# A change to a kernel

A Trainium2 kernel in raw Bass. Each change is traced through the code before it is run; then its result is given, and at the end why.

## The inputs

From the reference program:

~~~python
kernel_name = 'mk_cond_seq_d2_seqx_r2_caf0f7'
~~~

The reference program's inputs, by name, type and shape:

~~~text
x: float32 [16, 512, 512]
cond_2048: float32 [16, 1024]
mask_BxS_ff1: float32 [16, 512]
mask_BxSx1_fk1: float32 [16, 512, 1]
L0_cond_norm_w: float32 [512]
L0_cond_norm_b: float32 [512]
L0_cond_q_w: float32 [512, 512]
L0_cond_q_b: float32 [512]
L0_cond_k_w: float32 [512, 512]
L0_cond_k_b: float32 [512]
L0_cond_v_w: float32 [512, 512]
L0_cond_v_b: float32 [512]
L0_cond_emb_w: float32 [1024, 1024]
L0_cond_emb_b: float32 [1024]
L0_cond_sb_norm_w: float32 [512]
L0_cond_sb_norm_b: float32 [512]
L0_cond_out_w: float32 [512, 512]
L0_cond_out_b: float32 [512]
L1_cond_ln_w: float32 [512]
L1_cond_ln_b: float32 [512]
L1_cond_Wq: float32 [512, 512]
L1_cond_bq: float32 [512]
L1_cond_Wk: float32 [512, 512]
L1_cond_bk: float32 [512]
L1_cond_Wv: float32 [512, 512]
L1_cond_bv: float32 [512]
L1_cond_W_emb: float32 [1024, 1024]
L1_cond_b_emb: float32 [1024]
L1_cond_ln2_w: float32 [512]
L1_cond_ln2_b: float32 [512]
L1_cond_W_out: float32 [512, 512]
L1_cond_b_out: float32 [512]
~~~

## The kernel

This version passes the check below. Parts that the changes do not touch are left out, as marked.

~~~python
from contextlib import ExitStack
import concourse.bass as bass
from concourse import mybir
F32 = mybir.dt.float32
F32R = mybir.dt.float32r
ALU = mybir.AluOpType
ACT = mybir.ActivationFunctionType
AXX = mybir.AxisListType.X
P = 128
T = 512
D = 512
TT = T // P
# ... lines 13 to 33 left out
def high_of_weight(act, raw, row_scale, hi, hi_done, src=lambda w: w, dst=lambda w: w):
    for kt in range(KT):
        if row_scale is None:
            act.activation(dst(hi[:, kt, :]), src(raw[:, kt, :]), ACT.Copy).then_inc(hi_done, 1)
        else:
            act.activation(dst(hi[:, kt, :]), src(raw[:, kt, :]), ACT.Copy, scale=row_scale[:, kt:kt + 1]
                           ).then_inc(hi_done, 1)
def low_of_weight(dve, raw, row_scale, hi, lo, hi_done, lo_done, src=lambda w: w, dst=lambda w: w):
    for kt in range(KT):
# ... lines 43 to 46 left out
        else:
            last = dve.scalar_tensor_tensor(out=dst(lo[:, kt, :]), in0=src(raw[:, kt, :]),
                                            scalar=row_scale[:, kt:kt + 1], in1=high,
                                            op0=ALU.mult, op1=ALU.subtract)
# ... lines 51 to 53 left out
        def sb(name, shape):
            return ctx.enter_context(nc.sbuf_tensor(name, shape, F32))
# ... lines 56 to 59 left out
        self.cols = sb("b_cols", [P, B_ROWS])
        self.eb = [self.cols[:, 16 * i:16 * i + 8] for i in range(2)]
        self.n2w = [self.cols[:, 16 * i + 8:16 * i + 12] for i in range(2)]
        self.n2b = [self.cols[:, 16 * i + 12:16 * i + 16] for i in range(2)]
        self.lnw, self.lnb, self.k_b = (self.cols[:, 32 + 4 * i:36 + 4 * i] for i in range(3))
def attention_phase(nc, shared, x, mask, mask1, norm_w, norm_b, q_w, q_b, k_w, k_b, v_w, v_b, cond, films, b_vectors,
                    yT_dram, sums_dram, mb_dram, mb1_dram):
    B = x.shape[0]
    with ExitStack() as ctx:
        def sb(name, shape, dt=F32):
            return ctx.enter_context(nc.sbuf_tensor(name, shape, dt))
        def bank(name):
            return ctx.enter_context(nc.psum_tensor(name, [P, 512], F32))
        def sem(name):
            return ctx.enter_context(nc.semaphore(name))
        w_hi = {n: sb(f"w{n}_hi", [P, KT, D], F32R) for n in "qkv"}
        w_lo = {n: sb(f"w{n}_lo", [P, KT, D], F32R) for n in "qkv"}
        q_stack = sb("q_stack", [P, NG, HG, T], F32R)
        k_stack = sb("k_stack", [P, NG, HG, T], F32R)
        probs = sb("probs", [P, TT, HG, T])
        probs_sum = sb("probs_sum", [P, HG, T])
        xT_hi = sb("xT_hi", [P, KT, T], F32R)
        xT_lo = sb("xT_lo", [P, KT, T], F32R)
        v_sb = sb("v_sb", [P, TT, D])
        x_sb = sb("x_sb", [P, TT, D])
        stage = {n: sb(f"{n}_stage", [P, 2, T], F32R) for n in "qk"}
        y_stage = sb("y_stage", [P, 2, T])
        sums_stage = sb("sums_stage", [P, T])
        negmax = sb("negmax", [P, SLOTS])
        shift = sb("shift", [SLOTS, 2, P], F32R)
        ident = shared.ident
        head_sel = sb("head_sel", [P, NG, DH0])
        small_rows = sb("small_rows", [2 * KT, P])
        small_cols = sb("small_cols", [P, 2 * KT])
        nw, nb = (small_cols[:, KT * i:KT * (i + 1)] for i in range(2))
        bias_cols = sb("bias_cols", [P, 2, NG])
        bias = {n: bias_cols[:, i, :] for i, n in enumerate("qk")}
        v_bias = sb("v_bias", [P, D])
        mask_col = sb("mask_col", [P, TT, B])
        raw_bias = probs_sum[:, 0:2, :]
        full_bias = probs_sum[:, 2:4, :]
        emb = [[part.rearrange("p c n -> p (c n)").rearrange("p (c n) -> p c n", c=2)
                for part in (x_sb[:, :, :], probs[:, 0, :, :], probs[:, 1, :, :], last)]
               for last in (v_sb[:, :, :], probs[:, 2, :, :])]
        cond_rows = v_sb[0:B, 0:2, :].rearrange("p a n -> p (a n)")
        b_rows = v_sb[0:B_ROWS, 2, 0:P]
        ones = y_stage[0:2, 0, :]
        condT = sb("condT", [P, CT, DH0])
        row_sel = sb("row_sel", [P, B])
        film_rows = raw_bias
        film_c = sb("film_c", [P, 2, KT, B])
        w_raw = {n: probs[:, i, :, :] for i, n in enumerate("qkv")}
        mb_full = probs[0:B, 3, 0, :]
        mb1_full = y_stage[0:B, 1, :]
        mask_full = sums_stage[0:B, :]
        mb = probs[0:B, 3, 1:3, :]
        nb_rep = probs[:, 3, 3, :].rearrange("p (k c) -> p k c", k=KT)
        stats = sb("stats", [P, TT, 6])
# ... lines 118 to 123 stand in the diff
        y_bank = bank("y_bank")
        sums_bank = bank("sums_bank")
        work_bank = [bank(f"work_bank{i}") for i in range(2)]
        ident_zero, ident_done = sem("ident_zero"), sem("ident_done")
        norm_in, bias_in, mask_in = sem("norm_in"), sem("bias_in"), sem("mask_in")
        cond_in, b_rows_in, emb_in = sem("cond_in"), sem("b_rows_in"), sem("emb_in")
        cond_act, cond_turned, condT_done = sem("cond_act"), sem("cond_turned"), sem("condT_done")
        film_full, film_copied, row_sel_done = sem("film_full"), sem("film_copied"), sem("row_sel_done")
        film_made, film_step = sem("film_made"), sem("film_step")
        ones_set, ones_in, head_sel_zero = sem("ones_set"), sem("ones_in"), sem("head_sel_zero")
        w_in = {n: sem(f"w{n}_in") for n in "qkv"}
        cols_made, cols_done = sem("cols_made"), sem("cols_done")
        nb_rep_done = sem("nb_rep_done")
        w_hi_done, w_split = {n: sem(f"w{n}_hi_done") for n in "qkv"}, sem("w_split")
        bias_made, bias_full, v_bias_done = sem("bias_made"), sem("bias_full"), sem("v_bias_done")
        bias_turned, bias_done = sem("bias_turned"), sem("bias_done")
# ... lines 140 to 145 stand in the diff
        shift_hi, shift_in = sem("shift_hi"), [sem(f"shift_in{g}") for g in range(NG)]
        max_full, max_done = sem("max_full"), sem("max_done")
        exp_full, exp_done = sem("exp_full"), sem("exp_done")
        probs_added, pv_done = sem("probs_added"), sem("pv_done")
        v_done, v_added = sem("v_done"), sem("v_added")
        y_read, y_stored = sem("y_read"), [sem(f"y_stored{i}") for i in range(2)]
        sums_full, sums_read, sums_stored = sem("sums_full"), sem("sums_read"), sem("sums_stored")
        def uses_of(g, last):
            u = []
            if not last or g < NG - 2:
                u += ["q", "k"]
            if g == 0:
                u += ["v2"]
            if g == 1 and not last:
                u += [f"x{tt}" for tt in range(TT - 1)]
            if g == NG - 1 and not last:
                u += ["v0"]
            if not last or g < NG - 1:
                u += ["m"]
            if g == 1 and not last:
                u += [f"x{TT - 1}"]
            if g == 0:
                u += ["v3"]
            if g == NG - 1 and not last:
                u += ["v1"]
            return u
# ... lines 172 to 178 stand in the diff
            return range(min(k * 3 // 2, SLOTS), min((k + 1) * 3 // 2, SLOTS))
        def exp_of(b, g, k):
            if k >= LAG:
                return b, g, k - LAG
            return (b, g - 1, k - LAG + SLOTS) if g else (b - 1, NG - 1, k - LAG + SLOTS)
        def use(b, g, what, last=False):
            n = len(FIRST_USES) + sum(len(uses_of(h, last)) for h in range(g)) + uses_of(g, last).index(what)
            return n, b * USES + n
        def step_of(b, g):
            return b * NG + g
        HIGHS = 2 * NG + TT
        def high_count(b, g, i):
            return TT + 4 + HIGHS * b + (2 * g + (TT if g > 1 else 0)) + i + 1
        STACK_DMAS = 2 * 3 + 1
        HIGH_ROWS = {"q": (0, 2), "k": (0, 1)}
        LOW_ROW = {"q": 1, "k": 2}
        def stack_rows(n, row, g):
            dst = {"q": q_stack, "k": k_stack}[n]
            return dst[DH0 * row:DH0 * row + DH0, g, :, :].bitcast(F32)
        order = {n: dict(src=by_head, dst=as_by_head) if n in "qk" else {} for n in "qkv"}
        def add_probs(eng, s, mt, first=False):
            eng.wait_ge(exp_done, SLOTS * s + HG * (mt + 1))
            if mt == 1:
                if not first:
                    eng.wait_ge(sums_full, s)
                so_far = probs[:, 0, :, :]
            else:
                eng.wait_ge(probs_added, (TT - 1) * s + mt - 1)
                so_far = probs_sum[:, :, :]
            eng.tensor_tensor(probs_sum[:, :, :], so_far, probs[:, mt, :, :], ALU.add
                               ).then_inc(probs_added, 1)
        block = ctx.enter_context(nc.Block())
        @block.sync
        def _(sp):
            sp.dma_start(x_sb[:, :, :], x[0].rearrange("(t p) d -> p t d", p=P)).then_inc(x_in, DMA)
            for i, src in enumerate((norm_w, norm_b)):
                sp.dma_start(small_rows[KT * i:KT * (i + 1), :], src.rearrange("(t p) -> t p", p=P)
                             ).then_inc(norm_in, DMA)
            def load_weight(n, w):
                sp.dma_start(w_raw[n], w.rearrange("(t p) n -> p t n", p=P)).then_inc(w_in[n], DMA)
            def load_emb(i, part):
                sp.dma_start(emb[i][part], films[i][part * 2 * P:(part + 1) * 2 * P, :]
                             .rearrange("(c p) n -> p c n", p=P)).then_inc(emb_in, DMA)
            load_weight("q", q_w)
            sp.dma_start(mask_full, mask).then_inc(mask_in, DMA)
            sp.dma_start(mb1_full, mask1).then_inc(mask_in, DMA)
            load_weight("k", k_w)
            sp.dma_start(cond_rows, cond).then_inc(cond_in, DMA)
            for dst, src in ((raw_bias[:, 0, :], q_b), (raw_bias[:, 1, :], k_b), (v_bias[:, :], v_b)):
                sp.dma_start(dst, src.partition_broadcast(P)).then_inc(bias_in, DMA)
            load_weight("v", v_w)
            at = 0
            for v in b_vectors:
                n = v.shape[0] // P
                sp.dma_start(b_rows[at:at + n, :], v.rearrange("(t p) -> t p", p=P)).then_inc(b_rows_in, DMA)
                at += n
            sp.wait_ge(mb_step, 6)
            sp.dma_start(mb_dram, mb).then_inc(mb_stored, DMA)
            sp.dma_start(mb1_dram, mb1_full).then_inc(mb_stored, DMA)
# ... lines 238 to 269 left out
            for part in range(4):
                load_emb(1, part)
            shift_rows(0, 0, FIRST_USES.index("m") + 1)
            def step(b, g, last=False, first=False):
                if not last or g < NG - 2:
                    s_b, s_g = (b, g + 2) if g + 2 < NG else (b + 1, g + 2 - NG)
                    if not (first and g + 2 < NG):
                        sp.wait_ge(exp_full, SLOTS * (step_of(b, g) - 1))
                    mask_rows(s_b, s_g)
                if not last or g < NG - 2:
                    sp.wait_ge(work_read, use(b, g, "q", last)[1] + 1)
                    stack_low("q", s_g)
                if not last or g < NG - 2:
                    sp.wait_ge(work_read, use(b, g, "k", last)[1] + 1)
                    stack_low("k", s_g)
                if not (first and g == 0):
                    store_y(b, g - 1) if g else store_y(b - 1, NG - 1)
                if g == 0 and not first:
                    store_sums(b - 1)
                if not last or g < NG - 1:
                    n_b, n_g = (b, g + 1) if g + 1 < NG else (b + 1, 0)
                    shift_rows(n_b, n_g, use(b, g, "m", last)[1] + 1)
                if g == 2 and not last and not (type(b) is int and b + 2 >= B):
                    sp.wait_ge(work_full, use(b, 1, f"x{TT - 1}")[1] + 1)
                    load_x(b + 2)
            def load_x(b):
                sp.dma_start(x_sb[:, :, :], x[b].rearrange("(t p) d -> p t d", p=P)).then_inc(x_in, DMA)
            def store_y(b, g):
                sp.wait_ge(y_read, step_of(b, g) + 1)
                sp.dma_start(yT_dram[b].rearrange("(j g l) t -> g j l t", j=HG, g=NG)[g], y_stage[:, g % 2, :]).then_inc(y_stored[g % 2], DMA)
            def store_sums(b):
                sp.wait_ge(sums_read, b + 1)
                for j in range(HG):
                    sp.dma_start(sums_dram[b][NG * j:NG * j + NG, :], sums_stage[DH0 * j:DH0 * j + NG, :]
                                 ).then_inc(sums_stored, DMA)
            sp.wait_ge(film_full, 2)
            load_x(1)
            for g in range(NG):
                step(0, g, first=True)
            with sp.Fori(1, B - 2) as b:
                for g in range(NG):
                    step(b, g)
            for g in range(NG):
                step(B - 2, g)
            for g in range(NG):
                step(B - 1, g, last=True)
            store_y(B - 1, NG - 1)
            store_sums(B - 1)
            for i in range(2):
                sp.wait_ge(y_stored[i], DMA * B * NG // 2)
            sp.wait_ge(sums_stored, DMA * HG * B)
        @block.gpsimd
        def _(pool):
            pool.memset(minus_half[:, :], -0.5).then_inc(ident_zero, 1)
            pool.memset(ident[:, :], 0.0).then_inc(ident_zero, 1)
            pool.wait_ge(ident_zero, 2)
            pool.affine_select(out=ident[:, :], in_=ident[:, :], compare_op=ALU.not_equal, fill=1.0,
                               base=0, pattern=[[-1, P]], channel_multiplier=1).then_inc(ident_done, 1)
# ... lines 328 to 337 stand in the diff
                    return
                add_probs(pool, s, 1, first)
                add_probs(pool, s, 2)
                if g == 0 and not last:
                    inverse_deviation(b + 1)
                add_probs(pool, s, 3)
            inverse_deviation(0)
            for g in range(NG):
                step(0, g, first=(g == 0))
            with pool.Fori(1, B - 1) as b:
                for g in range(NG):
                    step(b, g)
            for g in range(NG):
                step(B - 1, g, last=True)
        @block.tensor
        def _(pe):
            def three_passes(out, lhs, rhs):
                n = 0
                for kt in range(KT):
                    for a, c in ((0, 0), (0, 1), (1, 0)):
                        last = pe.matmul(out, lhs(a, kt), rhs(c, kt), start=(n == 0), stop=(n == 3 * KT - 1))
                        n += 1
                return last
            wq_parts = {n: (w_hi[n], w_lo[n]) for n in "qkv"}
            xT = (xT_hi, xT_lo)
            def take_bank(n):
                static, number = n
                if static >= 2:
                    pe.wait_ge(work_read, number - 1)
                return work_bank[static % 2][:, :]
            def project_quarter(what, g, out, kt, first, stop):
                for i, (a, c) in enumerate(((0, 0), (0, 1), (1, 0))):
                    if what in "qk":
                        lhs, rhs = wq_parts[what][a][:, kt, g * P:(g + 1) * P], xT[c][:, kt, :]
                    else:
                        lhs, rhs = xT[c][:, kt, g * P:(g + 1) * P], wq_parts["v"][a][:, kt, :]
                    last = pe.matmul(out, lhs, rhs, start=(first and i == 0), stop=(stop and i == 2))
                if stop:
                    last.then_inc(work_full, 1)
            def transpose_x(tt, number):
                out = take_bank(number)
                for kt in range(KT):
                    last = pe.transpose(out[:, kt * P:(kt + 1) * P], x_sb[:, tt, kt * P:(kt + 1) * P], ident[:, :])
                last.then_inc(work_full, 1)
            def max_scores(b, g, m, first=False):
                j, nt = m // TT, m % TT
                if m == 0:
                    pe.wait_ge(stack_in[g], DMA * STACK_DMAS * (b + 1))
                if not (first and m < 2):
                    pe.wait_ge(max_done, SLOTS * step_of(b, g) + m - 1)
                pe.matmul(max_bank[m % 2][:, :], q_stack[0:ROWS_MAX, g, j, nt * P:(nt + 1) * P],
                          k_stack[0:ROWS_MAX, g, j, :], start=True, stop=True).then_inc(max_full, 1)
            def transpose_max(b, g, number):
                out = take_bank(number)
                pe.wait_ge(max_done, SLOTS * (step_of(b, g) + 1))
                pe.transpose(out[0:SLOTS, 0:P], negmax[:, :], ident[:, :]).then_inc(work_full, 1)
            def exp_scores(b, g, k, first=False):
                mt, j = k // HG, k % HG
# ... lines 396 to 456 left out
            for tt in range(TT):
                pe.wait_ge(xhat_done, tt + 1)
# ... lines 459 to 501 left out
                exp_scores(b, g, e, first)
                before = (b, g - 1) if g else (b - 1, NG - 1)
                if e == 6 and not first:
                    weigh_values(*before, 2)
                    weigh_values(*before, 3)
                    sum_probs(*before)
                if e == 8:
                    weigh_values(b, g, 0)
                    weigh_values(b, g, 1)
            def step(b, g, last=False, first=False):
                banks = {}
                has_next = not last or g < NG - 1
                n_b, n_g = (b, g + 1) if g + 1 < NG else (b + 1, 0)
                for k in range(SLOTS):
                    if not (first and g == 0 and k < LAG):
                        exp_slot(*exp_of(b, g, k), first and g == 0)
                    if first and g == 0 and k == LAG:
                        film_columns(1)
                    if has_next:
                        for m in maxima(k)[:1]:
                            max_scores(n_b, n_g, m)
                        if k == MAX_TURN:
                            transpose_max(n_b, n_g, use(b, g, "m", last))
                    for name, slots in QUARTERS.items():
                        if name in "qk":
                            if last and g >= NG - 2:
                                continue
                            what, tile, u = name, (g + 2) % NG, name
                        elif g == 0 or (g == NG - 1 and not last):
                            tile = (2 if g == 0 else 0) + (name == "v'")
                            what, u = "v", f"v{tile}"
                        else:
                            continue
                        for kt in range(KT):
                            if slots[kt] != k:
                                continue
                            if name == "q" and kt == 0 and g == 2:
                                pe.wait_ge(work_read, use(b, 1, f"x{TT - 1}")[1] + 1)
                            if kt == 0:
                                banks[name] = take_bank(use(b, g, u, last))
                            project_quarter(what, tile, banks[name], kt, kt == 0, kt == KT - 1)
                    if g == 1 and not last and k in X_TURNS:
                        tt = X_TURNS.index(k)
                        pe.wait_ge(xhat_done, TT * (b + 1) + tt + 1)
                        transpose_x(tt, use(b, 1, f"x{tt}"))
                    if has_next:
                        for m in maxima(k)[1:]:
                            max_scores(n_b, n_g, m)
            for g in range(NG):
                step(0, g, first=True)
            with pe.Fori(1, B - 1) as b:
                for g in range(NG):
                    step(b, g)
            for g in range(NG):
                step(B - 1, g, last=True)
            for e in range(SLOTS - LAG, SLOTS):
                exp_slot(B - 1, NG - 1, e)
            weigh_values(B - 1, NG - 1, 2)
            weigh_values(B - 1, NG - 1, 3)
# ... lines 561 to 566 stand in the diff
                               work_bank[count % 2][:, :].rearrange("p (k t) -> p k t", k=KT),
                               ACT.Copy).then_inc(hi_done, 1)
            def high_of(what, g, number, count):
                act.wait_ge(work_full, number + 1)
                act.activation(stage[what][:, 0, :], work_bank[count % 2][:, :], ACT.Identity,
                               bias=bias[what][:, g:g + 1]).then_inc(hi_done, 1)
            def stack_high(what, g, highs):
                act.wait_ge(hi_done, highs)
                for row in HIGH_ROWS[what]:
                    act.dma_start(stack_rows(what, row, g), stage[what][:, 0, :].bitcast(F32)).then_inc(stack_in[g], DMA)
            def mask_value(b, mt, number):
                act.wait_ge(work_read, number + 1)
                act.activation(v_sb[:, mt, :], v_sb[:, mt, :], ACT.Copy, scale=mask_scale(b, mt)
                               ).then_inc(v_done, 1)
            def mask_scale(b, mt):
                return mask_col[:, mt, bass.ds(b, 1)]
            def exp(b, g, k, first=False):
                mt, j = k // HG, k % HG
                s = step_of(b, g)
                act.wait_ge(exp_full, SLOTS * s + k + 1)
                if j == 0 and not first:
                    act.wait_ge(pv_done, TT * (s - 1) + mt + 1)
                    act.wait_ge(probs_added, (TT - 1) * (s - 1) + max(mt, 1))
                act.activation(probs[:, mt, j, :], exp_bank[k % 2][:, :], ACT.Exp).then_inc(exp_done, 1)
            def copy_y(b, g):
                s = step_of(b, g)
                act.wait_ge(pv_done, TT * (s + 1))
                if not (type(b) is int and b == 0 and g < 2):
                    act.wait_ge(y_stored[g % 2], DMA * (b * (NG // 2) + g // 2))
                act.activation(y_stage[:, g % 2, :], y_bank[:, :], ACT.Copy).then_inc(y_read, 1)
            def copy_sums(b):
                act.wait_ge(sums_full, NG * (b + 1))
                if not (type(b) is int and b == 0):
                    act.wait_ge(sums_stored, DMA * HG * b)
                act.activation(sums_stage[:, :], sums_bank[:, :], ACT.Copy).then_inc(sums_read, 1)
            def high_of_w(n):
                act.wait_ge(w_in[n], DMA)
                high_of_weight(act, w_raw[n], nw, w_hi[n], w_hi_done[n], **order[n])
            def copy_film(i):
                act.wait_ge(film_full, i + 1)
                for half, src in enumerate((sums_bank, y_bank)):
                    act.activation(film_rows[:, half, :], src[:, :], ACT.Copy).then_inc(film_copied, 1)
            act.wait_ge(cond_in, DMA)
            act.activation(cond_rows, cond_rows, ACT.Silu).then_inc(cond_act, 1)
            act.wait_ge(cols_done, 1)
            high_of_w("q")
            for tt in range(TT):
                high_of_x(tt, tt, tt)
            high_of_w("k")
            act.wait_ge(bias_done, 2)
            n = TT
            for g in range(2):
                for what in "qk":
                    if g == 1:
                        act.wait_ge(stack_in[0], DMA * STACK_DMAS)
                    high_of(what, g, n, n)
                    n += 1
                    stack_high(what, g, n)
            copy_film(0)
            high_of_w("v")
            act.wait_ge(cols_done, 2)
            mask_value(0, 0, n + 1)
            mask_value(0, 1, n + 2)
            copy_film(1)
            def exp_slot(b, g, e, first=False):
                exp(b, g, e, first)
                if e == 6 and not first:
                    copy_y(*((b, g - 1) if g else (b - 1, NG - 1)))
                if e == 8 and g == 0 and not first:
                    copy_sums(b - 1)
            def step(b, g, last=False, first=False):
                for k in range(SLOTS):
                    if not (first and g == 0 and k < LAG):
                        exp_slot(*exp_of(b, g, k), first and g == 0)
                    for what in "qk":
                        if k == QUARTERS[what][-1] and (not last or g < NG - 2):
                            p_b, p_g = (b, g + 1) if g + 1 < NG else (b + 1, 0)
                            act.wait_ge(stack_in[p_g], DMA * STACK_DMAS * (p_b + 1))
# ... lines 645 to 650 stand in the diff
                        high_of_x(tt, number, static)
                    if k == 12 and (g == 0 or (g == NG - 1 and not last)):
                        mt = 2 if g == 0 else 0
                        mask_value(b if g == 0 else b + 1, mt, use(b, g, f"v{mt}", last)[1])
                if g == 0 or (g == NG - 1 and not last):
                    mt = 3 if g == 0 else 1
                    mask_value(b if g == 0 else b + 1, mt, use(b, g, f"v{mt}", last)[1])
            for g in range(NG):
                step(0, g, first=True)
            with act.Fori(1, B - 1) as b:
                for g in range(NG):
                    step(b, g)
            for g in range(NG):
                step(B - 1, g, last=True)
            for e in range(SLOTS - LAG, SLOTS):
                exp_slot(B - 1, NG - 1, e)
            copy_y(B - 1, NG - 1)
            copy_sums(B - 1)
        @block.vector
        def _(dve):
            def statistics_of_x(b):
                dve.wait_ge(x_in, DMA * (b + 1))
                for tt in range(TT):
                    last = dve.bn_stats(stats[:, tt, :], x_sb[:, tt, :])
                last.then_inc(ln_stats, 1)
                dve.wait_ge(ln_stats, 2 * b + 1)
                dve.memset(var_eps[:, :], EPS)
                for tt in range(TT):
                    last = dve.bn_aggr(mv[:, tt, :], stats[:, tt, :])
                last.then_inc(ln_stats, 1)
            def normalise_x(b, tiles):
                dve.wait_ge(rstd_done, b + 1)
                for tt in tiles:
                    dve.tensor_scalar(x_sb[:, tt, :], x_sb[:, tt, :], mv[:, tt, 0:1], rstd[:, tt:tt + 1],
                                      ALU.subtract, ALU.mult).then_inc(xhat_done, 1)
            def low_of_x(tt, static, hi_count):
                dve.wait_ge(hi_done, hi_count)
                cols = slice(tt * P, (tt + 1) * P)
                dve.tensor_tensor(xT_lo[:, :, cols], work_bank[static % 2][:, :].rearrange("p (k t) -> p k t", k=KT),
                                  xT_hi[:, :, cols].bitcast(F32), ALU.subtract).then_inc(work_read, 1)
            def low_of(what, g, static, hi_count):
                dve.wait_ge(hi_done, hi_count)
                dve.scalar_tensor_tensor(out=stage[what][:, 1, :], in0=work_bank[static % 2][:, :],
                                         scalar=bias[what][:, g:g + 1], in1=stage[what][:, 0, :].bitcast(F32),
                                         op0=ALU.add, op1=ALU.subtract).then_inc(work_read, 1)
            def add_value_bias(b, mt, static, number):
                dve.wait_ge(work_full, number + 1)
                if not (type(b) is int and b == 0):
                    dve.wait_ge(pv_done, TT * (step_of(b, 0) - 1) + mt + 1)
                dve.tensor_tensor(v_sb[:, mt, :], work_bank[static % 2][:, :], v_bias[:, :], ALU.add
                                  ).then_inc(work_read, 1)
            def maximum(b, g, m):
                dve.wait_ge(max_full, SLOTS * step_of(b, g) + m + 1)
                dve.tensor_reduce(negmax[:, m:m + 1], max_bank[m % 2][:, :], AXX, ALU.max, negate=True
                                  ).then_inc(max_done, 1)
            def split_shift(b, g, static, number):
                s = step_of(b, g)
                dve.wait_ge(work_full, number + 1)
                if not (type(s) is int and s == 0):
# ... lines 710 to 726 left out
            normalise_x(0, range(TT))
# ... lines 728 to 732 left out
            dve.tensor_scalar(mb_full, mask_full, -1.0, 1.0, ALU.mult, ALU.add).then_inc(mb_step, 1)
            dve.tensor_scalar(mb1_full, mb1_full, -1.0, 1.0, ALU.mult, ALU.add).then_inc(mb_step, 1)
            dve.wait_ge(mb_step, 2)
            dve.tensor_scalar(mb_full, mb_full, -BIG, None, ALU.mult).then_inc(mb_step, 1)
            dve.tensor_scalar(mb1_full, mb1_full, -BIG, None, ALU.mult).then_inc(mb_step, 1)
# ... lines 738 to 759 left out
            dve.tensor_reduce(row_sel[:, :], ident[:, :].rearrange("p (j b) -> p b j", j=HG)[:, 0:B, :], AXX, ALU.add
                              ).then_inc(row_sel_done, 1)
            low_of_w("k")
            copy_bias(0)
            add_bias(1)
            copy_bias(1)
            dve.wait_ge(bias_done, 2)
            n = TT
            for what in "qk":
                low_of(what, 0, n, n + 1)
                n += 1
            dve.wait_ge(cols_made, 3)
            dve.tensor_copy(shared.cols[:, :], max_bank[0][:, 0:B_ROWS]).then_inc(cols_done, 1)
            def by_row(column):
                return column.unsqueeze(2).broadcast_to([P, KT, B])
            film_a, film_b = shared.film_a, shared.film_b
            def add_film_bias(i):
                dve.wait_ge(film_made, i + 1)
                e = (exp_bank[1], sums_bank)[i][:, 0:2 * KT * B].rearrange("p (c b) -> p c b", b=B)
                dve.tensor_tensor(film_a[i][:, :, :], e[:, 0:KT, :], by_row(shared.eb[i][:, 0:KT]), ALU.add)
                dve.tensor_tensor(film_b[i][:, :, :], e[:, KT:2 * KT, :], by_row(shared.eb[i][:, KT:2 * KT]), ALU.add
                                  ).then_inc(film_step, 1)
            for what in "qk":
                low_of(what, 1, n, n + 1)
                n += 1
            n -= 1
            for m in range(SLOTS):
                maximum(0, 0, m)
                if m == 6:
                    low_of_w("v")
                if m == 10:
                    dve.wait_ge(bias_made, 3)
                    dve.tensor_tensor(v_bias[:, :], y_bank[:, :], v_bias[:, :], ALU.add).then_inc(v_bias_done, 1)
            dve.wait_ge(cols_done, 3)
            add_film_bias(0)
            split_shift(0, 0, n + 1, n + 1)
            dve.wait_ge(v_bias_done, 1)
            add_value_bias(0, 0, n + 2, n + 2)
            add_value_bias(0, 1, n + 3, n + 3)
            def finish_film():
                add_film_bias(1)
                dve.wait_ge(film_step, 2)
                for i in range(2):
                    dve.tensor_scalar(film_a[i][:, :, :], film_a[i][:, :, :], 1.0, None, ALU.add).then_inc(film_step, 1)
                dve.wait_ge(film_step, 4)
                for i in range(2):
                    dve.tensor_tensor(film_c[:, i, :, :], film_a[i][:, :, :], by_row(shared.n2b[i]), ALU.mult
                                      ).then_inc(film_step, 1)
                dve.wait_ge(film_step, 6)
                for i in range(2):
                    dve.tensor_tensor(film_a[i][:, :, :], film_a[i][:, :, :], by_row(shared.n2w[i]), ALU.mult)
                    dve.tensor_tensor(film_b[i][:, :, :], film_b[i][:, :, :], film_c[:, i, :, :], ALU.add)
            def step(b, g, last=False):
                has_next = not last or g < NG - 1
                n_b, n_g = (b, g + 1) if g + 1 < NG else (b + 1, 0)
                for k in range(SLOTS):
                    if has_next:
                        for m in maxima(k):
                            maximum(n_b, n_g, m)
# ... lines 819 to 826 stand in the diff
                    if k == 11 and (g == 0 or (g == NG - 1 and not last)):
                        mt = 2 if g == 0 else 0
                        add_value_bias(b if g == 0 else b + 1, mt, *use(b, g, f"v{mt}", last))
                    if has_next and k == MAX_TURN:
                        split_shift(n_b, n_g, *use(b, g, "m", last))
                    if g == 0 and not last and k == 13:
                        statistics_of_x(b + 1)
                        if type(b) is int and b == 0:
                            finish_film()
                if g == 0 or (g == NG - 1 and not last):
                    mt = 3 if g == 0 else 1
                    add_value_bias(b if g == 0 else b + 1, mt, *use(b, g, f"v{mt}", last))
            for g in range(NG):
                step(0, g)
            with dve.Fori(1, B - 1) as b:
                for g in range(NG):
                    step(b, g)
            for g in range(NG):
                step(B - 1, g, last=True)
            for mt in range(1, TT):
                add_probs(dve, step_of(B - 1, NG - 1), mt)
def projection_phase(nc, shared, x, out0_w, out0_b, q_w, q_b, k_w, v_w, v_b, out1_w, out1_b, yT_dram, sums_dram,
                     mb_dram, out):
    B = x.shape[0]
    SILUS = KT - 1
    with ExitStack() as ctx:
        def sb(name, shape, dt=F32):
            return ctx.enter_context(nc.sbuf_tensor(name, shape, dt))
        def sem(name):
            return ctx.enter_context(nc.semaphore(name))
        WEIGHTS = ("out0", "q", "k", "v", "out1")
        w_hi = {n: sb(f"b_w{n}_hi", [P, KT, D], F32R) for n in WEIGHTS}
        w_lo = {n: sb(f"b_w{n}_lo", [P, KT, D], F32R) for n in WEIGHTS}
        area0 = sb("area0", [P, 4, TT * D])
        area1 = sb("area1", [P, 4, TT * D])
        def tiles(area, i):
            return area[:, i, :].rearrange("p (t n) -> p t n", t=TT)
        yT_sb, x_sb, yn, x1hat = (tiles(area0, i) for i in range(4))
        ekT, ek, v_sb, q_sb = (tiles(area1, i) for i in range(4))
        eqT = ekT
        w_raw = {n: tiles(area1, i) for i, n in enumerate(("k", "out1", "v", "q"))}
        result = sb("result", [P, TT, D])
        w_raw["out0"] = result[:, :, :]
        silu = sb("silu", [P, SILUS, T])
        sT_hi = sb("sT_hi", [P, KT, T], F32R)
        sT_lo = sb("sT_lo", [P, KT, T], F32R)
        x1T_hi = sb("x1T_hi", [P, KT, T], F32R)
        x1T_lo = sb("x1T_lo", [P, KT, T], F32R)
        sums_sb = sb("b_sums", [H0, T])
        mask_bias = sb("mask_bias", [P, T])
        rows = {n: sb(f"row_{n}", [P, D]) for n in ("out0", "q", "v", "out1")}
        att_bd = sb("att_bd", [P, KT, P])
        lnb_rep = att_bd
        ident, film_a, film_b, mask_col = shared.ident, shared.film_a, shared.film_b, shared.mask1_col
        k_bias = sb("b_k_bias", [P, NG])
        stats = sb("b_stats", [P, TT, 6])
        mv = {n: sb(f"mv_{n}", [P, TT, 2]) for n in ("y0", "x1", "y1")}
        var_eps = {n: sb(f"var_eps_{n}", [P, TT]) for n in ("y0", "x1", "y1")}
        rstd = {n: sb(f"rstd_{n}", [P, TT]) for n in ("y0", "x1", "y1")}
# ... lines 886 to 892 left out
        RING = 6
# ... lines 894 to 907 left out
        rstd_done = {n: sem(f"rstd_done_{n}") for n in ("y0", "x1", "y1")}
# ... lines 909 to 930 left out
                n = len(order_of("last")) + TILES * "LM".index(what) + tile
# ... lines 932 to 952 left out
        def _(sp):
# ... lines 954 to 956 left out
            def load_x(b, tt):
                sp.dma_start(x_sb[:, tt, :], x[b][tt * P:(tt + 1) * P, :]).then_inc(x_in[tt], DMA)
# ... lines 959 to 1153 left out
        def _(act):
            def silus(kind, b, what, film, row, count, tiles=range(KT)):
                for kt in tiles:
# ... lines 1157 to 1162 left out
                    act.activation(silu[:, kt % SILUS, :], bank(u), ACT.Silu, scale=film_columns(film_a[film], kt, row),
                                   bias=film_columns(film_b[film], kt, row)).then_inc(bank_read[u[0] % RING], 1)
# ... lines 1165 to 1179 left out
            def iteration(kind, b):
                for g in range(NG):
# ... lines 1182 to 1184 left out
                    act.activation(ekT[:, g, :], ekT[:, g, :], ACT.Exp, bias=kmax[:, g:g + 1],
# ... lines 1186 to 1188 left out
                for tt in range(TT):
                    wait_read(act, kind, b, "V", tt)
                    act.activation(v_sb[:, tt, :], v_sb[:, tt, :], ACT.Copy, scale=mask_col[:, tt, bass.ds(b, 1)]
# ... lines 1192 to 1207 left out
        def _(pool):
            def inverse_deviation(n, row):
                pool.wait_ge(ln_step[n], 3 * (row + 1))
                pool.tensor_tensor(rstd[n][:, :], var_eps[n][:, :], minus_half[:, :], ALU.pow).then_inc(rstd_done[n], 1)
# ... lines 1212 to 1216 left out
            def bias_x(row):
                for tt in range(TT):
                    pool.wait_ge(x_in[tt], DMA * (row + 1))
                    pool.tensor_tensor(x_sb[:, tt, :], x_sb[:, tt, :], rows["out0"][:, :], ALU.add).then_inc(x_biased, 1)
            def bias_result(row, tiles):
                for tt in tiles:
# ... lines 1223 to 1225 left out
                    pool.tensor_tensor(result[:, tt, :], x_sb[:, tt, :], rows["out1"][:, :], ALU.add
# ... lines 1227 to 1262 left out
        def _(dve):
# ... lines 1264 to 1267 left out
            def statistics(n, row, src, write, written):
# ... lines 1269 to 1277 left out
                for tt in range(TT):
                    last = dve.bn_aggr(mv[n][:, tt, :], stats[:, tt, :])
                last.then_inc(ln_step[n], 1)
                dve.wait_ge(ln_step[n], 3 * row + 2)
                dve.tensor_tensor(var_eps[n][:, :], mv[n][:, :, 1], var_eps[n][:, :], ALU.add).then_inc(ln_step[n], 1)
            def normalise(n, row, src, dst):
                dve.wait_ge(rstd_done[n], row + 1)
                for tt in range(TT):
                    dve.tensor_scalar(dst[:, tt, :], src[:, tt, :], mv[n][:, tt, 0:1], rstd[n][:, tt:tt + 1],
                                      ALU.subtract, ALU.mult).then_inc(hat_done[n], 1)
            def normalised_heads(kind, b, what, rec, split, order, n, row):
                def write(tt):
                    u = use(kind, b, what, tt)
                    full(u)
                    dve.tensor_tensor(yn[:, tt, :].rearrange(split, **order), bank(u).rearrange(split, **order),
                                      rec(tt), ALU.mult).then_inc(read(u), 1)
# ... lines 1294 to 1311 left out
            def C(kind, b, row):
                def write(tt):
# ... lines 1314 to 1316 left out
                    dve.tensor_tensor(x_sb[:, tt, :], bank(u), x_sb[:, tt, :], ALU.add).then_inc(read(u), 1)
                statistics("x1", row, x_sb, write, lambda tt: wait_read(dve, kind, b, "C", tt))
# ... lines 1319 to 1361 left out
            normalise("x1", 0, x_sb, x1hat)
# ... lines 1363 to 1370 left out
            def iteration(kind, b):
# ... lines 1372 to 1407 left out
                if kind != "last":
                    normalise("x1", b + 1, x_sb, x1hat)
                dve.wait_ge(att_made, b + 1)
                dve.wait_ge(krec_done, b + 1)
                for half in range(2):
                    at = slice(DH1 * half, DH1 * (half + 1))
                    last = dve.tensor_tensor(att_bd[at, :, at], att_bank[at, :].rearrange("p (k c) -> p k c", k=KT)[:, :, at],
                                             krec[at, :].unsqueeze(2).broadcast_to([DH1, KT, DH1]), ALU.mult)
# ... lines 1416 to 1472 left out
~~~

## The check

Each version is built for the chip and then run in the instruction-level simulator with its race detector on. The run must end, and the outputs must be finite and agree with the reference within bounds. A version can fail by a data race, a semaphore race, a deadlock, NaN or inf, wrong values, a read of memory that it has not written, or a refusal by the build. The simulator fills memory that was never written with NaN and refuses most reads of bytes that still belong to an earlier tile.

## Change 1, to the kernel above

~~~diff
--- before.py
+++ after.py
@@ -118,6 +118,8 @@
         mv = sb("mv", [P, TT, 2])
         var_eps = sb("var_eps", [P, TT])
         rstd = sb("rstd", [P, TT])
+        minus_mean = sb("minus_mean", [P, TT])
+        minus_ratio = sb("minus_ratio", [P, TT])
         minus_half = sb("minus_half", [P, TT])
         max_bank = [bank(f"max_bank{i}") for i in range(2)]
         exp_bank = [bank(f"exp_bank{i}") for i in range(2)]
@@ -140,6 +142,7 @@
         mb_step, mb_stored = sem("mb_step"), sem("mb_stored")
         x_in, ln_stats, var_done = sem("x_in"), sem("ln_stats"), sem("var_done")
         rstd_done, xhat_done = sem("rstd_done"), sem("xhat_done")
+        mean_negated, ratio_done = sem("mean_negated"), sem("ratio_done")
         work_full, work_read = sem("work_full"), sem("work_read")
         hi_done = sem("hi_done")
         stack_in = [sem(f"stack_in{g}") for g in range(NG)]
@@ -172,7 +175,7 @@
         FIRST_USES = [f"x{tt}" for tt in range(TT)] + ["q0", "k0", "q1", "k1", "m", "v0", "v1"]
         USES = sum(len(uses_of(g, False)) for g in range(NG))
         assert USES % 2 == 0
-        QUARTERS = {"q": (0, 1, 2, 3), "k": (4, 5, 6, 7), "v": (8, 9, 10, 11), "v'": (13, 14, 15, 15)}
+        QUARTERS = {"q": (0, 1, 2, 3), "k": (4, 5, 6, 7), "v": (8, 9, 10, 10), "v'": (13, 14, 15, 15)}
         X_TURNS = (8, 9, 11, 13)
         MAX_TURN = 12
         def maxima(k):
@@ -328,10 +331,14 @@
             def inverse_deviation(b):
                 pool.wait_ge(ln_stats, 2 * (b + 1))
                 pool.tensor_tensor(var_eps[:, :], mv[:, :, 1], var_eps[:, :], ALU.add).then_inc(var_done, 1)
+                pool.tensor_scalar(minus_mean[:, :], mv[:, :, 0], -1.0, None, ALU.mult).then_inc(mean_negated, 1)
                 if not (type(b) is int and b == 0):
                     pool.wait_ge(xhat_done, TT * b)
                 pool.wait_ge(var_done, b + 1)
                 pool.tensor_tensor(rstd[:, :], var_eps[:, :], minus_half[:, :], ALU.pow).then_inc(rstd_done, 1)
+                pool.wait_ge(rstd_done, b + 1)
+                pool.wait_ge(mean_negated, b + 1)
+                pool.tensor_tensor(minus_ratio[:, :], minus_mean[:, :], rstd[:, :], ALU.mult).then_inc(ratio_done, 1)
             def step(b, g, first=False, last=False):
                 s = step_of(b, g)
                 if last and g == NG - 1:
@@ -561,6 +568,10 @@
             sum_probs(B - 1, NG - 1)
         @block.scalar
         def _(act):
+            def normalise_x(b, tt):
+                act.wait_ge(ratio_done, b + 1)
+                act.activation(x_sb[:, tt, :], x_sb[:, tt, :], ACT.Identity, scale=rstd[:, tt:tt + 1],
+                               bias=minus_ratio[:, tt:tt + 1]).then_inc(xhat_done, 1)
             def high_of_x(tt, number, count):
                 act.wait_ge(work_full, number + 1)
                 act.activation(xT_hi[:, :, tt * P:(tt + 1) * P],
@@ -645,6 +656,8 @@
                             static, number = use(b, g, what, last)
                             high_of(what, (g + 2) % NG, number, static)
                             stack_high(what, (g + 2) % NG, high_count(b, g, "qk".index(what)))
+                    if g == 1 and not last and 5 <= k < 5 + TT:
+                        normalise_x(b + 1, k - 5)
                     if g == 1 and not last and k in X_TURNS:
                         tt = X_TURNS.index(k)
                         static, number = use(b, 1, f"x{tt}")
@@ -819,8 +832,6 @@
                     for i, what in enumerate("qk"):
                         if k == QUARTERS[what][-1] + 1 and (not last or g < NG - 2):
                             low_of(what, (g + 2) % NG, use(b, g, what, last)[0], high_count(b, g, i))
-                    if g == 1 and not last and 5 <= k < 5 + TT:
-                        normalise_x(b + 1, [k - 5])
                     if g == 1 and not last and k - 1 in X_TURNS:
                         tt = X_TURNS.index(k - 1)
                         low_of_x(tt, use(b, 1, f"x{tt}")[0], high_count(b, 1, 2 + tt))
~~~

### Trace

1. Hunks in order.
- Hunk 1 adds SBUF tensors `minus_mean` and `minus_ratio`, each [128, 4] fp32.
- Hunk 2 adds semaphores `mean_negated` and `ratio_done`.
- Hunk 3 changes the `"v"` slots from (8, 9, 10, 11) to (8, 9, 10, 10), touching PE order into `work_bank`.
- Hunk 4 adds two Pool instructions and two waits to `inverse_deviation`.
- Hunk 5 adds an ACT `normalise_x` that reads `rstd` and `minus_ratio`, rewrites `x_sb` and increments `xhat_done`.
- Hunk 6 calls it at `g == 1`, k = 5..8.
- Hunk 7 removes the DVE call at the same k. The DVE prologue call `normalise_x(0, range(TT))` stays.

2. Space. Growth is 32 bytes of data per partition. Bytes of the printed tensors, with KT = NG = HG = TT = 4, SLOTS = 16, DH0 = 32 and CT = 8 (four emb parts of 2·128 rows), are as follows. Weights take 49152, stacks 65536, probs 32768, probs_sum 8192, xT 16384, v_sb and x_sb 16384, stage 8192, y_stage 4096 and sums_stage 2048, giving 202752. Negmax, shift, head_sel, small_rows, small_cols, bias_cols, v_bias and condT add 5248, giving 208000. Stats, mv, var_eps, rstd and minus_half add 176, and ident and cols about 688, giving 208864. Tensors scaled by B add about 132 bytes per batch row if the shared film and mask tensors are fp32. The Trainium skill's SBUF page gives about 208 KiB usable, or 212992 bytes. B is `x.shape[0]`, and B = 16 would leave about 1,800 bytes before growth. An exact total cannot be formed, but so small a growth would break the build only if almost nothing were left.

3. Legality. `pool.tensor_scalar(minus_mean, mv[:, :, 0], -1.0, None, ALU.mult)` reads SBUF with a step of two elements and writes SBUF, so Pool touches no PSUM. The ACT instruction is Identity with `scale=rstd[:, tt:tt + 1]` and `bias=minus_ratio[:, tt:tt + 1]`, both [128, 1] fp32. The ScalarE page allows per-partition scale and bias pointers together. Its arithmetic is x·rstd + (−mean·rstd), equal to (x − mean)·rstd apart from fp32 rounding.

4. First values. Are the new operands written before ACT reads them? ACT in step(0, 1) calls `normalise_x(1, 0)` and waits `ratio_done` ≥ 2. The Pool prologue `inverse_deviation(0)` gives 1; the call in step(0, 0) gives 2. Within the call Pool waits `rstd_done` ≥ b + 1 and `mean_negated` ≥ b + 1 before `minus_ratio`, so both same-engine reads after writes are waited for. ACT's single wait also covers `rstd`. For a middle trip b = 5, ACT wants 7 and Pool's sixth loop-side call produces 7. The last call is in step(B − 2), wanting B; Pool makes B in all. Counts agree.

5. Overwriting `rstd` and `minus_ratio`. Can Pool replace them while ACT still reads? Before both writes Pool runs `pool.wait_ge(xhat_done, TT * b)`. For b = 2 that is 8: four DVE increments for batch 0 and four ACT increments for batch 1. ACT's reads of batch 1 have completed by then. `minus_mean` is written ahead of that wait, but only Pool reads it; before the call Pool waits `probs_added` in `add_probs(pool, s, 2)`, incremented by the addition of `add_probs(pool, s, 1)`, which comes after the previous product, so that product has finished reading.

6. Overwriting `mv` and `var_eps` after the removed DVE wait on `rstd_done`. What now holds DVE's next `memset` and `bn_aggr` behind Pool's reads? `statistics_of_x(b)` waits `x_in` ≥ 16(b + 1). For b ≥ 2, `load_x(b)` is issued in SP step(b − 2, 2) after `work_full` reaches the x3 use of step(b − 2, 1). That transpose waits `xhat_done`, which comes from ACT after `ratio_done` for batch b − 1, after `mean_negated` and `rstd_done`. The chain closes it.
For b = 1 nobody on DVE waits `ratio_done`. DVE's retained prologue `normalise_x(0, ...)` waits `rstd_done` ≥ 1. Pool's `minus_mean` read of `mv` precedes `rstd` on a per-core FIFO, and completion of `rstd` needs all cores, so the earlier read has finished on each. Ordered as well.

7. `x_sb`. ACT rewrites it in place. The DVE `bn_stats` reads finish before `ln_stats`, Pool waits that, and ACT waits Pool. PE then waits `xhat_done` ≥ TT(b + 1) + tt + 1: for b = 0, tt = 0 that is 5, the first ACT increment. The reload waits on x3's `work_full`, behind all four ACT writes. No unordered pair remains.

8. `xhat_done` now has two incrementing engines. Could a wait be met by the wrong one? ACT's first increment follows `ratio_done` ≥ 2, which follows Pool's `xhat_done` ≥ 4, so all four DVE increments precede every ACT increment. Values 1..4 come only from DVE and later values only from ACT in order.

9. Deadlock. ACT at step(b, 1), k = 5, waits for Pool's call in step(b, 0), which sits after `add_probs(pool, s, 2)`. That needs `exp_done` at 16s + 12. LAG's value is omitted; by then ACT has issued exps through index 21 − LAG of step (b, 0), sufficient for any LAG up to 10. `exp_of` and `film_columns(1)` at k == LAG suggest a small LAG.
Pool also needs `sums_full` ≥ s, made by PE at e == 6 of (b, 0), and `ln_stats`, made by DVE at step(b, 0), k = 13. Neither asks for ACT's work after k = 5 of (b, 1). Pool's third addition stands after the call; ACT demands it only at mt = 3, exp 12 of (b, 1), later than the blocked point for such a LAG.
PE at k = 8 needs ACT's tile 0 from k = 5. ACT before then needs exps PE issues by k = 5. Tile 3 at ACT k = 8 precedes PE's turn at 13, and `high_of_x(0)` at k = 8 comes after PE has only needed tile 0. The loop is not closed.

10. Slots for `"v"`. In PE at g = 0 the uses are q, k, v2, m, v3. v2 takes its bank at k = 8, runs kt 2 and 3 both at k = 10 by the `for kt in range(KT)` loop, and stops with kt = 3. Its `work_full` still precedes `transpose_max` at 12, so bank order and numbers hold. DVE's `add_value_bias` at k == 11 and ACT's `mask_value` at k == 12 both wait on counts. The accumulation start is still kt = 0. `"v"` runs only at g = 0 and g = 3, so the X_TURNS of g = 1 are unaffected.

11. Weighing. The riskiest new access is Pool's read of `mv[:, :, 0]` in batch 0 against DVE's `bn_aggr` of batch 1; DVE's prologue `dve.wait_ge(rstd_done, b + 1)` together with Pool's FIFO closes it. Later batches are closed by `act.wait_ge(ratio_done, b + 1)` through the transpose and reload chain. What remains open is the exact space sum and the value of LAG. The forecast is a pass.

Verdict before the run: it passes the check (chance of passing: 88 in 100).

### Result

The version passed the check. It also gave the right result on a Trainium2 chip.

## Why change 1 passed

A near version failed with a data race:

~~~text
RaceCondition: Single-core race (core 0)
WRITE(mv) without proper synchronization with prior op READ(mv) which is Pool instruction #11, but this WRITE is only synchronized with Pool instructions through #10.
Prior Instruction I-419 :  PL TensorScalarPtr out=[dt.float32@minus_mean_set:[[4, 128], [1, 4]]] in=[dt.float32@mv_set:[[8, 128], [2, 4]], -1] op0=AluOpType.mult reverse0=False op1=AluOpType.bypass reverse1=False apply_transpose=False is_tensor_scalar_addr=False is_scalar_tensor_tensor=False is_tensor_tensor_scan=False negate_second_output=False  update:S[mean_negated]++1
[cut]
~~~

From that version to this one:

~~~diff
--- before.py
+++ after.py
@@ -332,9 +332,9 @@
                 pool.wait_ge(ln_stats, 2 * (b + 1))
                 pool.tensor_tensor(var_eps[:, :], mv[:, :, 1], var_eps[:, :], ALU.add).then_inc(var_done, 1)
+                pool.tensor_scalar(minus_mean[:, :], mv[:, :, 0], -1.0, None, ALU.mult).then_inc(mean_negated, 1)
                 if not (type(b) is int and b == 0):
                     pool.wait_ge(xhat_done, TT * b)
                 pool.wait_ge(var_done, b + 1)
                 pool.tensor_tensor(rstd[:, :], var_eps[:, :], minus_half[:, :], ALU.pow).then_inc(rstd_done, 1)
-                pool.tensor_scalar(minus_mean[:, :], mv[:, :, 0], -1.0, None, ALU.mult).then_inc(mean_negated, 1)
                 pool.wait_ge(rstd_done, b + 1)
                 pool.wait_ge(mean_negated, b + 1)
~~~

The place most easily broken is `mv` in the first batch. Pool now reads it in `pool.tensor_scalar(minus_mean[:, :], mv[:, :, 0], ...)`, and DVE overwrites it through `bn_aggr` in `statistics_of_x(1)`, reached in step(0, 0) at k = 13. DVE waits neither `mean_negated` nor `ratio_done`; on Pool's progress it has the prologue `dve.wait_ge(rstd_done, b + 1)`, value 1.

In this version the `minus_mean` read stands ahead of the `ALU.pow` instruction that increments `rstd_done`. Each Q7 core takes the read first, as it stands ahead in Pool's queue, and completion of the later instruction needs all eight cores (GPSIMD page). DVE's wait therefore covers the read.

The near version put the read after the pow. Its message says the `WRITE(mv)` is synchronized with Pool only through #10, while the read is #11 and increments `mean_negated`. That fits the pow being #10. The writing instruction is not named; it is likely the batch 1 `bn_aggr`. The rule comes from the message: a wait on a Pool compute instruction's increment covers Pool's compute instructions up to that one, no further.

Later batches rest on `act.wait_ge(ratio_done, b + 1)`, `xhat_done`, the transpose and the `x_sb` reload, a chain ending at `x_in`.

The trace in hindsight. Step 6 decided it: it asked what holds `bn_aggr` behind Pool's `mv` read, saw that "nobody on DVE waits `ratio_done`", and closed batch 1 with the prologue wait plus Pool's order. The near version's race is that pair with the order reversed. The counts in steps 4, 5 and 8 recount correctly. Step 2 left the space sum inexact, and the pass settles that the space suffices. Step 9 rested on the left-out LAG and on the left-out body of `sum_probs`; the pass settles that no deadlock arises at the values used. The chip run reported separately gave the right result.

To carry over. When a consumer moves to another engine and new instructions read a buffer that the old engine rewrites, find the semaphore the rewriter actually waits on, and check that every new read stands before the compute instruction that increments it in its engine's queue, or is covered through a chain of waits that ends at that semaphore, as in the later batches here.
